# A change to a kernel

A Trainium2 kernel in Tile. Each change is traced through the code before it is run; then its result is given, and at the end why.

## The inputs

From the reference program:

~~~python
kernel_name = 'mk_conv_seq_d2_conv_nchw64_d1e6c0'
~~~

The reference program's inputs, by name, type and shape:

~~~text
x: float32 [16, 64, 128, 128]
L0_conv_lpf: float32 [7]
L1_conv_fg_w1: float32 [16, 64]
L1_conv_fg_w2: float32 [64, 16]
L1_conv_q_w: float32 [64, 64]
L1_conv_q_b: float32 [64]
L1_conv_sr1_w: float32 [64, 64, 8, 8]
L1_conv_sr1_b: float32 [64]
L1_conv_ln1_g: float32 [64]
L1_conv_ln1_b: float32 [64]
L1_conv_kv1_w: float32 [64, 128]
L1_conv_kv1_b: float32 [128]
L1_conv_sr2_w: float32 [64, 64, 16, 16]
L1_conv_sr2_b: float32 [64]
L1_conv_ln2_g: float32 [64]
L1_conv_ln2_b: float32 [64]
L1_conv_kv2_w: float32 [64, 128]
L1_conv_kv2_b: float32 [128]
L1_conv_dw_w: float32 [64, 1, 3, 3]
L1_conv_proj_w: float32 [64, 64]
L1_conv_proj_b: float32 [64]
~~~

## The kernel

This version passes the check below.

~~~python
from contextlib import ExitStack, nullcontext
import numpy as np
import concourse.bass as bass
import concourse.tile as tile
from concourse import mybir
from concourse._compat import with_exitstack
F32 = mybir.dt.float32
I32 = mybir.dt.int32
U8 = mybir.dt.uint8
AF = mybir.ActivationFunctionType
ALU = mybir.AluOpType
AX = mybir.AxisListType
PSUM = bass.MemoryType.PSUM
DRAM = bass.MemoryType.DRAM
B, C, H, W = 16, 64, 128, 128
NPIX = H * W
HALF = NPIX // 2
NH, D = 4, 16
RED = 16
NK1, NK2 = 256, 64
NK = NK1 + NK2
OUT0 = (0, 43, 85)
UPN = 91
UPT = 3 * UPN
WING = 127
SIDE = 61
MID0, MIDN, MIDU = 61, 6, 17
KY = 65
RANK = (NPIX - 1) // 2
GOAL, MISS = RANK + 9, 7
FINE = 5
BIG = 3.0e38
_CST = [
    ("ident", 128), ("ones", 128),
    ("fh", 128), ("fwc", 128), ("fws", 128), ("fwn", 128),
    ("iv1", 256), ("iv2", 256), ("ihc", 128), ("ihs", 128), ("center", 64), ("rank", 16),
]
_W1 = [
    ("ut", UPT), ("uw", WING), ("um", 32), ("dw", 2 * 64), ("dm", 4 * MIDN), ("dtp", 3 * 128), ("w1", 32), ("w2", 128),
]
_W2 = [
    ("k1", 128), ("k2", 128), ("v1", 64), ("v2", 64), ("q", 128), ("proj", 64), ("lng1", 1), ("lnb1", 1),
    ("lng2", 1), ("lnb2", 1), ("kb1", 1), ("vb1", 1), ("kb2", 1), ("vb2", 1), ("qb", 1), ("projb", 1), ("dw", 9),
    ("srb1", 1), ("srb2", 1),
]
def _cols(spec):
    at, o = {}, 0
    for n, w in spec:
        at[n] = slice(o, o + w)
        o += w
    return at, o
CST_AT, CST_N = _cols(_CST)
W1_AT, W1_N = _cols(_W1)
W2_AT, W2_N = _cols(_W2)
def _constants():
    c = np.zeros((128, CST_N), np.float64)
    i = np.arange(128)
    c[:, CST_AT["ident"]] = np.eye(128)
    c[:, CST_AT["ones"]] = 1.0
    turn = (i[:, None] * i[None, :]) % 128
    cos = np.cos(2 * np.pi * turn / 128)
    sin = np.sin(2 * np.pi * turn / 128)
    cos[turn % 64 == 32] = 0.0
    sin[turn % 64 == 0] = 0.0
    c[:, CST_AT["fh"]] = np.concatenate([cos[:, :65], -sin[:, 1:64]], 1)
    c[:, CST_AT["fwc"]] = cos / 128
    c[:, CST_AT["fws"]] = sin / 128
    c[:, CST_AT["fwn"]] = -sin / 128
    c[:, CST_AT["iv1"]] = np.concatenate([cos, sin], 1)
    c[:, CST_AT["iv2"]] = np.concatenate([-sin, cos], 1)
    fold = np.where((i == 0) | (i == 64), 1.0, 2.0)[:, None] / 128
    ihc, ihs = fold * cos, -fold * sin
    ihs[0] = ihc[64]
    c[:, CST_AT["ihc"]] = np.concatenate([ihc[:64], ihc[:64]])
    c[:, CST_AT["ihs"]] = np.concatenate([ihs[:64], ihs[:64]])
    c[:, CST_AT["rank"]] = np.arange(16)
    c[:, CST_AT["center"]] = ((i[:, None] % 64) == np.arange(C)[None, :]) - 1.0 / C
    vinit = np.zeros((128, 384), np.float32)
    for h in range(NH):
        for j in range(2):
            vinit[:, 128 * j + 32 * h + 16 : 128 * j + 32 * h + 32] = 1.0
        r, at = 64 * (h % 2), 256 + 64 * (h // 2) + 32 * (h % 2)
        vinit[r : r + 64, at + 16 : at + 32] = 1.0
    return c.astype(np.float32), vinit
@with_exitstack
def spectral_gate_attention(ctx: ExitStack, tc: tile.TileContext, x, cst, vinit, w1, w2, sr1, sr2, out):
    nc = tc.nc
    const = ctx.enter_context(tc.tile_pool(name="const", bufs=1))
    dram = ctx.enter_context(tc.tile_pool(name="dram", bufs=1, space=DRAM))
    csb = const.tile([128, CST_N], F32, name="csb")
    nc.sync.dma_start(out=csb, in_=cst)
    def cs(name, rows=128):
        return csb[0:rows, CST_AT[name]]
    ident = cs("ident")
    zd = [dram.tile([C, H, W], F32, name=f"zd{b}") for b in range(B)]
    xfd = [dram.tile([C, H, W], F32, name=f"xfd{b}") for b in range(B)]
    phase1(tc, nc, cs, ident, x, w1, dram, zd, xfd)
    phase2(tc, nc, cs, ident, vinit, w2, sr1, sr2, zd, xfd, out)
@with_exitstack
def phase1(ctx, tc, nc, cs, ident, x, w1, dram, zd, xfd):
    G = 4
    NG = C // G
    wp = ctx.enter_context(tc.tile_pool(name="p1w", bufs=1))
    big = ctx.enter_context(tc.tile_pool(name="p1big", bufs=1))
    small = ctx.enter_context(tc.tile_pool(name="p1small", bufs=1))
    st = ctx.enter_context(tc.tile_pool(name="p1s", bufs=22))
    work = ctx.enter_context(tc.tile_pool(name="p1work", bufs=2))
    io = ctx.enter_context(tc.tile_pool(name="p1io", bufs=3))
    ps2 = ctx.enter_context(tc.tile_pool(name="p1ps2", bufs=3, space=PSUM))
    ps1 = ctx.enter_context(tc.tile_pool(name="p1ps1", bufs=2, space=PSUM))
    w1s = wp.tile([128, W1_N], F32, name="w1s")
    nc.sync.dma_start(out=w1s, in_=w1)
    ut = w1s[:, W1_AT["ut"]]
    uw = w1s[:, W1_AT["uw"]]
    um = w1s[:, W1_AT["um"]]
    dw = w1s[:, W1_AT["dw"]].rearrange("p (k n) -> p k n", k=2)
    dm = w1s[:, W1_AT["dm"]]
    dtp = w1s[:, W1_AT["dtp"]].rearrange("p (j n) -> p j n", j=3)
    w1b = w1s[:, W1_AT["w1"]]
    w2b = w1s[:, W1_AT["w2"]]
    def bank(name):
        return ps1.tile([128, 512], F32, name=name, tag="b1")
    def banks(name):
        return ps2.tile([128, 2, 512], F32, name=name, tag="b2")
    shifts = {}
    def medians(b):
        xm = []
        for f in range(2):
            t = big.tile([128, HALF], F32, name=f"xm{b}_{f}", tag=f"xm{f}")
            for i in range(2):
                xv = x[b + i].rearrange("c (f h) w -> f c (h w)", f=2)
                nc.sync.dma_start(out=t[64 * i : 64 * i + 64, :], in_=xv[f])
            xm.append(t)
        def small1(name, tag, dtype=F32, bufs=None):
            return small.tile([128, 1], dtype, name=f"{name}{b}", tag=tag, bufs=bufs)
        def counts(thr, op, name):
            cs_ = []
            for f in range(2):
                hit = big.tile([128, HALF], U8, name=f"hit{b}_{name}{f}", tag="hit")
                cnt = small1(f"cnt{name}{f}_", f"cnt{f}")
                nc.vector.tensor_scalar(hit, xm[f], thr, None, op, ALU.add, accum_out=cnt)
                cs_.append(cnt)
            return cs_
        def below(key, bit):
            c0, c1 = counts(key.bitcast(F32), ALU.is_lt, f"{bit}_")
            less = small1(f"less{bit}_", "less", I32)
            nc.vector.tensor_scalar(less, c0, c1, float(RANK), ALU.add, ALU.is_gt)
            return less
        NS = 4
        L = HALF // NS
        def search(low, high):
            key = small1("key_s", "key", I32, 2)
            nc.vector.memset(key, 0)
            for bit in range(31, -1, -1):
                less = below(key, bit)
                flip = small1(f"flip{bit}_", "flip", I32)
                new = small1(f"key{bit}_", "key", I32, 2)
                if bit == 31:
                    nc.vector.tensor_scalar(flip, less, 31, 31, ALU.logical_shift_left, ALU.arith_shift_right)
                    nc.vector.tensor_scalar(new, flip, 1 << 30, None, ALU.bitwise_xor)
                else:
                    nc.vector.tensor_scalar(
                        flip, less, bit, (1 << bit) >> 1, ALU.logical_shift_left, ALU.bitwise_xor
                    )
                    nc.vector.tensor_tensor(new, key, flip, ALU.bitwise_xor)
                key = new
            nc.vector.tensor_copy(low, key.bitcast(F32))
            c0, c1 = counts(low, ALU.is_le, "le")
            same = small1("same", "less", I32)
            nc.vector.tensor_scalar(same, c0, c1, float(RANK + 2), ALU.add, ALU.is_ge)
            least = small.tile([128, 2 * NS], F32, name=f"least{b}", tag="least")
            for f in range(2):
                for s in range(NS):
                    up = big.tile([128, L], F32, name=f"up{b}_{f}{s}", tag="hit")
                    cut = xm[f][:, s * L : (s + 1) * L]
                    nc.vector.tensor_scalar(up, cut, low, BIG, ALU.is_le, ALU.mult)
                    j = NS * f + s
                    nc.vector.tensor_tensor_reduce(
                        up, up, cut, 1.0, BIG, ALU.add, ALU.min, accum_out=least[:, j : j + 1]
                    )
            nc.vector.tensor_reduce(high, least, AX.X, ALU.min)
            nc.vector.copy_predicated(high, same, low)
        def miss(thr, name, tag):
            c0, c1 = counts(thr, ALU.is_lt, name)
            d = small1(f"d{name}_", tag)
            nc.vector.tensor_scalar(d, c0, c1, float(-GOAL), ALU.add, ALU.add)
            return d
        FEW = 1024
        sums = small.tile([128, 4], F32, name=f"sums{b}", tag="sums")
        for f in range(2):
            nc.vector.tensor_reduce(sums[:, f : f + 1], xm[f][:, 0:FEW], AX.X, ALU.add)
        mean, over = small1("mean", "mean"), small1("over", "over")
        nc.vector.tensor_scalar(mean, sums[:, 0:1], sums[:, 1:2], 0.5 / FEW, ALU.add, ALU.mult)
        for f in range(2):
            hit = big.tile([128, FEW], F32, name=f"more{b}_{f}", tag="hit")
            nc.vector.tensor_scalar(
                hit, xm[f][:, 0:FEW], mean, None, ALU.max, ALU.add, accum_out=sums[:, 2 + f : 3 + f]
            )
        nc.vector.tensor_scalar(over, sums[:, 2:3], sums[:, 3:4], 0.5 / FEW, ALU.add, ALU.mult)
        nc.vector.tensor_tensor(over, over, mean, ALU.subtract)
        ta, tb = small1("ta", "ta"), small1("tb", "tb")
        nc.vector.scalar_tensor_tensor(ta, over, -0.25, mean, ALU.mult, ALU.add)
        nc.vector.scalar_tensor_tensor(tb, over, 0.25, mean, ALU.mult, ALU.add)
        da = miss(ta, "a", "da")
        yield
        db = miss(tb, "b", "db")
        yield
        for i in range(FINE):
            span, rise = small1(f"span{i}_", "span"), small1(f"rise{i}_", "rise")
            nc.vector.tensor_scalar(rise, db, da, 1.0, ALU.subtract, ALU.max)
            nc.vector.reciprocal(rise, rise)
            nc.vector.tensor_tensor(span, ta, tb, ALU.subtract)
            nc.vector.tensor_tensor(span, span, rise, ALU.mult)
            t = small1(f"t{i}_", "t")
            nc.vector.scalar_tensor_tensor(t, span, da, ta, ALU.mult, ALU.add)
            d = miss(t, f"{i}", "d")
            if i + 1 < FINE:
                for end, de, op in ((ta, da, ALU.is_le), (tb, db, ALU.is_gt)):
                    here = small1(f"here{i}_", "less", I32)
                    nc.vector.tensor_scalar(here, d, 0.0, None, op)
                    nc.vector.copy_predicated(end, here, t)
                    nc.vector.copy_predicated(de, here, d)
            yield
        cand = small.tile([128, 16 * NS], F32, name=f"cand{b}", tag="cand")
        for f in range(2):
            for s in range(NS):
                up = big.tile([128, L], F32, name=f"down{b}_{f}{s}", tag="hit")
                cut = xm[f][:, s * L : (s + 1) * L]
                nc.vector.tensor_scalar(up, cut, t, -BIG, ALU.is_ge, ALU.mult)
                nc.vector.tensor_tensor(up, up, cut, ALU.add)
                j = 8 * (NS * f + s)
                nc.vector.max(cand[:, j : j + 8], up)
            yield
        top = small.tile([128, 16], F32, name=f"top{b}", tag="top")
        rest = big.tile([128, 16 * NS], F32, name=f"rest{b}", tag="hit")
        nc.vector.max(top[:, 0:8], cand)
        nc.vector.match_replace(rest, top[:, 0:8], cand, -BIG)
        nc.vector.max(top[:, 8:16], rest)
        low, high = small1("low", "low"), small1("high", "high")
        for what, place in ((low, RANK + 1), (high, RANK + 2)):
            at_ = small1(f"at{place}_", "span")
            nc.vector.tensor_scalar(at_, d, float(GOAL - place), None, ALU.add)
            pick = small.tile([128, 16], F32, name=f"pick{b}_{place}", tag="pick")
            nc.vector.scalar_tensor_tensor(
                pick, cs("rank"), at_, top, ALU.is_equal, ALU.mult, accum_out=what
            )
        wrong, hidden = small1("wrong", "over"), small1("hidden", "rise")
        nc.vector.tensor_tensor(wrong, d, d, ALU.mult)
        nc.vector.tensor_scalar(wrong, wrong, float(MISS * MISS), None, ALU.is_gt)
        nc.vector.tensor_reduce(hidden, cand.rearrange("p (s k) -> p s k", k=8)[:, :, 7], AX.X, ALU.max)
        nc.vector.tensor_tensor(hidden, hidden, low, ALU.is_gt)
        nc.vector.tensor_tensor(wrong, wrong, hidden, ALU.max)
        line = dram.tile([128], F32, name=f"line{b}")
        nc.sync.dma_start(out=line.unsqueeze(1), in_=wrong)
        flags = big.tile([1, 128], F32, name=f"flags{b}", tag="hit")
        nc.sync.dma_start(out=flags, in_=line.unsqueeze(0))
        flag = small.tile([1, 1], I32, name=f"flag{b}", tag="flag")
        nc.vector.tensor_reduce(flag, flags, AX.X, ALU.max)
        yield
        any_ = nc.vector.value_load(flag, min_val=0, max_val=1)
        with tc.If(any_ > 0):
            search(low, high)
        hh = small1("hh", "span")
        nc.vector.tensor_scalar(hh, high, 0.5, None, ALU.mult)
        q = small1("q", "rise")
        nc.vector.scalar_tensor_tensor(q, low, 0.5, hh, ALU.mult, ALU.add)
        s = small1("s", "mean")
        nc.vector.tensor_scalar(s, q, -1.0, 0.0, ALU.mult, ALU.max)
        row = dram.tile([128], F32, name=f"row{b}")
        nc.sync.dma_start(out=row.unsqueeze(1), in_=s)
        sb = small.tile([128, 128], F32, name=f"sb{b}", tag="sb", bufs=5)
        nc.sync.dma_start(out=sb, in_=row.partition_broadcast(128))
        for i in range(2):
            shifts[b + i] = sb[:, 64 * i : 64 * i + 64]
        yield
    x4s, a_s, r_s, t4s, zs, fs, specs = {}, {}, {}, {}, {}, {}, {}
    shifted = []
    def load(b, g):
        c0 = G * g
        x4 = io.tile([128, G, W], F32, name=f"x4{b}_{g}", tag="x4")
        nc.gpsimd.dma_start(out=x4, in_=x[b, c0 : c0 + G].rearrange("c h w -> h c w"))
        shifted.append(
            nc.gpsimd.tensor_tensor(
                x4, x4, shifts[b][:, c0 : c0 + G].unsqueeze(2).to_broadcast([128, G, W]), ALU.add
            ).ins
        )
        x4s[b, g] = x4
    def up_rows(b, g, p):
        n = f"{b}_{g}{p}"
        a_ps = banks(f"aps{n}")
        for i in range(2):
            nc.tensor.matmul(a_ps[:, i, 0:UPT], x4s[b, g][:, 2 * p + i, :], ut, start=True, stop=True)
        a = work.tile([128, 2, UPT], F32, name=f"a{n}", tag="a", bufs=3)
        nc.scalar.copy(a, a_ps[:, :, 0:UPT])
        a_s[b, g, p] = a
    def up_cols(b, g, p):
        n = f"{b}_{g}{p}"
        a = a_s[b, g, p]
        r_s[b, g, p] = []
        for i in range(2):
            r_ps = banks(f"rps{n}{i}")
            for k in range(2):
                half = slice(64 * k, 64 * k + 64)
                nc.tensor.matmul(r_ps[0:WING, k, 0:UPT], uw[half], a[half, i, :], start=True, stop=True)
            r = work.tile([WING, 2, UPT], F32, name=f"r{n}{i}", tag="r", bufs=3)
            nc.scalar.activation(r, r_ps[0:WING, :, 0:UPT], AF.Relu, scale=4.0)
            r_s[b, g, p].append(r)
        if p == 0:
            return
        m_ps = bank(f"mps{n}")
        for q in range(2):
            a = a_s.pop((b, g, q))
            for i in range(2):
                s = 32 * (2 * q + i)
                nc.tensor.matmul(m_ps[s : s + 32, 0:UPT], um, a[:, i, :], start=True, stop=True)
        rm = work.tile([128, UPT], F32, name=f"rm{n}", tag="rm", bufs=1)
        nc.scalar.activation(rm, m_ps[:, 0:UPT], AF.Relu, scale=4.0)
        r_s[b, g] = rm
    def down_cols(b, g, p):
        n = f"{b}_{g}{p}"
        r = r_s.pop((b, g, p))
        if p == 0:
            t4s[b, g] = work.tile([UPN, 3, G, W], F32, name=f"t4{n}", tag="t4")
        t4 = t4s[b, g]
        t_ps = banks(f"tps{n}")
        for i in range(2):
            for j in range(3):
                for k in range(2):
                    at = 128 * j + 64 * k
                    nc.tensor.matmul(
                        t_ps[0:UPN, i, at : at + 64],
                        r[i][:, k, UPN * j : UPN * j + UPN],
                        dw[0:WING, k, :],
                        start=True,
                        stop=True,
                    )
        if p == 1:
            rm = r_s.pop((b, g))
            for j in range(3):
                nc.tensor.matmul(
                    t_ps[0:UPN, 0, 384 + 24 * j : 408 + 24 * j],
                    rm[:, UPN * j : UPN * j + UPN],
                    dm,
                    start=True,
                    stop=True,
                )
        for i in range(2):
            nc.scalar.copy(
                t4[:, :, 2 * p + i, :], t_ps[0:UPN, i, 0:384].rearrange("p (j w) -> p j w", j=3)
            )
        if p == 1:
            for j in range(3):
                nc.scalar.copy(
                    t4[:, j, :, MID0 : MID0 + MIDN],
                    t_ps[0:UPN, 0, 384 + 24 * j : 408 + 24 * j].rearrange("p (g w) -> p g w", g=G),
                )
    def down_rows(b, g):
        n = f"{b}_{g}"
        c0 = G * g
        t4 = t4s.pop((b, g))
        z_ps = bank(f"zps{n}")
        for j in range(3):
            nc.tensor.matmul(
                z_ps, dtp[0:UPN, j, :], t4[:, j].rearrange("p g w -> p (g w)"), start=(j == 0), stop=(j == 2)
            )
        z = io.tile([128, G, W], F32, name=f"z{n}", tag="z", bufs=2)
        nc.scalar.copy(z, z_ps.rearrange("p (g w) -> p g w", g=G))
        nc.gpsimd.dma_start(out=zd[b][c0 : c0 + G].rearrange("c h w -> h c w"), in_=z)
        zs[b, g] = z
    def fourier_rows(b, g):
        n = f"{b}_{g}"
        z = zs.pop((b, g))
        f_ps = bank(f"fps{n}")
        for i in range(G):
            nc.tensor.matmul(f_ps[:, 128 * i : 128 * i + 128], z[:, i, :], cs("fh"), start=True, stop=True)
        f = work.tile([128, G, 128], F32, name=f"f{n}", tag="f")
        nc.scalar.copy(f, f_ps.rearrange("p (g k) -> p g k", g=G))
        fs[b, g] = f
    def fourier_cols(b, g):
        n = f"{b}_{g}"
        f = fs.pop((b, g))
        s_ps = banks(f"sps{n}")
        sv = s_ps[:, :, 0 : G * KY].rearrange("p r (g k) -> p r g k", g=G)
        re, im = f[:, :, 0:KY], f[:, :, KY:128]
        nc.tensor.matmul(sv[:, 0], cs("fwc"), re, start=True, stop=False)
        nc.tensor.matmul(sv[:, 0, :, 1:64], cs("fws"), im, start=False, stop=True)
        nc.tensor.matmul(sv[:, 1], cs("fwn"), re, start=True, stop=False)
        nc.tensor.matmul(sv[:, 1, :, 1:64], cs("fwc"), im, start=False, stop=True)
        s = st.tile([128, 2, G, KY], F32, name=f"sp{n}", tag="sp")
        nc.scalar.copy(s, sv)
        specs[b, g] = s
    gates = {}
    def gate(b):
        mag = big.tile([128, KY, C], F32, name=f"mag{b}", tag="maggt")
        for g in range(NG):
            q1 = work.tile([128, G, KY], F32, name=f"q1{b}_{g}", tag="q1")
            nc.scalar.activation(q1, specs[b, g][:, 0], AF.Square)
            q2 = work.tile([128, G, KY], F32, name=f"q2{b}_{g}", tag="q2")
            nc.gpsimd.tensor_tensor(q2, specs[b, g][:, 1], specs[b, g][:, 1], ALU.mult)
            nc.gpsimd.tensor_tensor(q1, q1, q2, ALU.add)
            nc.scalar.activation(mag[:, :, G * g : G * g + G].rearrange("p k g -> p g k"), q1, AF.Sqrt)
            if g % 8 == 7:
                yield
        hid = big.tile([128, 2, 512], F32, name=f"hid{b}", tag="hid")
        for r in range(2):
            h_ps = bank(f"hps{b}_{r}")
            for q in range(4):
                t_ps = bank(f"mt{b}_{r}{q}")
                for i in range(4):
                    k = 2 * (16 * r + 4 * q + i)
                    nc.tensor.transpose(
                        t_ps[:, 128 * i : 128 * i + 128], mag[:, k : k + 2, :].rearrange("p k c -> p (k c)"), ident
                    )
                mt = work.tile([128, 512], F32, name=f"mts{b}_{r}{q}", tag="mt")
                nc.scalar.copy(mt, t_ps)
                nc.tensor.matmul(h_ps[32 * q : 32 * q + 32, :], w1b, mt, start=True, stop=True)
                if q == 1:
                    yield
            nc.scalar.activation(hid[:, r, :], h_ps, AF.Gelu)
            yield
        t_ps = bank(f"mtl{b}")
        nc.tensor.transpose(t_ps[0:64, 0:128], mag[:, KY - 1, :], ident)
        mt = work.tile([128, 512], F32, name=f"mtls{b}", tag="mt")
        nc.scalar.copy(mt[0:64, 0:128], t_ps[0:64, 0:128])
        h_ps = bank(f"hpsl{b}")
        nc.tensor.matmul(h_ps[0:16, 0:128], w1b[0:64, 0:16], mt[0:64, 0:128], start=True, stop=True)
        hidl = work.tile([16, 128], F32, name=f"hidl{b}", tag="hidl", bufs=1)
        nc.scalar.activation(hidl, h_ps[0:16, 0:128], AF.Gelu)
        gt = big.tile([128, C, KY], F32, name=f"gt{b}", tag="maggt")
        for r in range(2):
            for q in range(4):
                g_ps = bank(f"gps{b}_{r}{q}")
                for i in range(4):
                    nc.tensor.matmul(
                        g_ps[:, 128 * i : 128 * i + 128],
                        hid[32 * q : 32 * q + 32, r, 128 * i : 128 * i + 128],
                        w2b[32 * q : 32 * q + 32, :],
                        start=True,
                        stop=True,
                    )
                k = 8 * (4 * r + q)
                nc.scalar.activation(
                    gt[:, :, k : k + 8].rearrange("p c k -> p k c"),
                    g_ps.rearrange("p (k c) -> p k c", c=C),
                    AF.Sigmoid,
                )
            yield
        g_ps = bank(f"gpsl{b}")
        nc.tensor.matmul(g_ps[:, 0:64], hidl, w2b[0:16, 0:64], start=True, stop=True)
        nc.scalar.activation(gt[:, :, KY - 1], g_ps[:, 0:64], AF.Sigmoid)
        gates[b] = gt
        yield
    bts = {}
    def open_gate(b, g):
        s = specs[b, g]
        c0 = G * g
        gg = gates[b][:, c0 : c0 + G, :]
        nc.gpsimd.tensor_scalar(gg, gg, 1.0, None, ALU.add)
        for r in range(2):
            nc.gpsimd.tensor_tensor(s[:, r], s[:, r], gg, ALU.mult)
        nc.gpsimd.tensor_tensor(s[:, 0, :, 0], s[:, 0, :, 0], s[:, 1, :, KY - 1], ALU.subtract)
        nc.gpsimd.tensor_tensor(s[:, 1, :, 0], s[:, 1, :, 0], s[:, 0, :, KY - 1], ALU.add)
    def inverse_cols(b, g):
        n = f"{b}_{g}"
        s = specs.pop((b, g))
        b_ps = bank(f"bps{n}")
        for q in range(2):
            for r in range(2):
                for i in range(2):
                    nc.tensor.matmul(
                        b_ps[64 * i : 64 * i + 64, 256 * q : 256 * q + 256],
                        s[:, r, 2 * q + i, 0:64],
                        cs("iv2" if r else "iv1"),
                        start=(r == 0),
                        stop=(r == 1),
                    )
        bt = work.tile([128, 2, 2, W], F32, name=f"bt{n}", tag="bt")
        nc.scalar.copy(bt, b_ps.rearrange("p (q r w) -> p r q w", q=2, r=2))
        bts[b, g] = bt
    def inverse_rows(b, g):
        n = f"{b}_{g}"
        c0 = G * g
        bt = bts.pop((b, g))
        o_ps = banks(f"ops{n}")
        for r in range(2):
            for i in range(2):
                half = slice(64 * i, 64 * i + 64)
                nc.tensor.matmul(
                    o_ps[:, i, 0:256],
                    cs("ihs" if r else "ihc")[half],
                    bt[half, r].rearrange("p q w -> p (q w)"),
                    start=(r == 0),
                    stop=(r == 1),
                )
        xf = io.tile([128, G, W], F32, name=f"xf{n}", tag="xf", bufs=2)
        nc.scalar.copy(
            xf.rearrange("p (q i) w -> p i q w", i=2), o_ps[:, :, 0:256].rearrange("p i (q w) -> p i q w", q=2)
        )
        nc.gpsimd.dma_start(out=xfd[b][c0 : c0 + G].rearrange("c h w -> h c w"), in_=xf)
    U = 2 * NG
    FIRST = 14
    def at(u):
        return (u // U, (u % U) // 2, u % 2) if 0 <= u < B * U else None
    for _ in medians(0):
        pass
    load(0, 0)
    up_rows(0, 0, 0)
    running, net = None, None
    for u in range(B * U + FIRST + NG + 2):
        b, v = u // U, u % U
        if v == 0 and b % 2 == 0 and b + 2 < B:
            running = medians(b + 2)
        if running is not None and (u % 2 == 0 or v > U - 4):
            next(running, None)
        if v % 2 == 0 and at(u + 2):
            load(*at(u + 2)[:2])
        if v == 5 and 1 <= b <= B:
            net = gate(b - 1)
        if net is not None:
            next(net, None)
        w = u - FIRST - U
        for k, stage in ((-1, open_gate), (0, inverse_cols), (1, inverse_rows)):
            q = w - k
            if q >= 0 and q % U < NG and q // U < B:
                with tc.issue_after(shifted[-1]) if k < 0 else nullcontext():
                    stage(q // U, q % U)
        if at(u + 1):
            up_rows(*at(u + 1))
        if at(u):
            up_cols(*at(u))
        if at(u - 1):
            down_cols(*at(u - 1))
        for k, stage in ((3, down_rows), (4, fourier_rows), (5, fourier_cols)):
            if (u - k) % 2 == 0 and at(u - k):
                stage(*at(u - k)[:2])
@with_exitstack
def phase2(ctx, tc, nc, cs, ident, vinit, w2, sr1, sr2, zd, xfd, out):
    N = 512
    wp = ctx.enter_context(tc.tile_pool(name="p2w", bufs=1))
    kvp = ctx.enter_context(tc.tile_pool(name="p2kv", bufs=2))
    ks = ctx.enter_context(tc.tile_pool(name="p2ks", bufs=1))
    sm = ctx.enter_context(tc.tile_pool(name="p2small", bufs=2))
    io = ctx.enter_context(tc.tile_pool(name="p2io", bufs=3))
    pp = ctx.enter_context(tc.tile_pool(name="p2p", bufs=6))
    pss = ctx.enter_context(tc.tile_pool(name="p2pss", bufs=3, space=PSUM))
    psm = ctx.enter_context(tc.tile_pool(name="p2psm", bufs=1, space=PSUM))
    psa = ctx.enter_context(tc.tile_pool(name="p2psa", bufs=1, space=PSUM))
    w2s = wp.tile([128, W2_N], F32, name="w2s")
    nc.sync.dma_start(out=w2s, in_=w2)
    s1 = wp.tile([128, 4, 8, C], F32, name="s1")
    nc.sync.dma_start(out=s1, in_=sr1)
    s2 = wp.tile([128, 8, 16, C], F32, name="s2")
    nc.sync.dma_start(out=s2, in_=sr2)
    vbs, nms = [], []
    for i in range(3):
        vb = wp.tile([128, 384], F32, name=f"vb{i}", tag=f"vb{i}")
        nc.sync.dma_start(out=vb, in_=vinit)
        vbs.append(vb)
    for i in range(2):
        nm = wp.tile([128, 32], F32, name=f"nm{i}", tag=f"nm{i}")
        nc.gpsimd.memset(nm, 0.0)
        nms.append(nm)
    eps = wp.tile([128, 1], F32, name="eps")
    nc.vector.memset(eps, 1e-5)
    def wt(name, rows=64):
        return w2s[0:rows, W2_AT[name]]
    wq = wt("q", 128)
    qb = wt("qb", 128)
    projw = wt("proj", 128)
    projb = wt("projb", 128)
    dw = wt("dw")
    def misc(name):
        return psm.tile([128, 512], F32, name=name, tag="m")
    def pair(name):
        return pss.tile([128, 2, 512], F32, name=name, tag="s")
    xps = {}
    def load_images(b):
        xp = kvp.tile([128, 2, H // 2, W], F32, name=f"xp{b}", tag="xp", bufs=1)
        xps[b] = xp
        for i in range(2):
            v = xfd[b + i].rearrange("c (r y) w -> y c r w", y=2)
            for y in range(2):
                for r in range(0, H // 2, 16):
                    nc.sync.dma_start(out=xp[64 * y : 64 * y + 64, i, r : r + 16], in_=v[y][:, r : r + 16])
                    yield
    c1, c2 = slice(0, NK1), slice(NK1, NK)
    def keys_values(b, xp):
        kgs = [kvp.tile([128, NK], F32, name=f"kg{b + i}", tag="kg", bufs=3) for i in range(2)]
        vts = [ks.tile([64, NK + NK2], F32, name=f"vt{b + i}", tag=f"vt{i}") for i in range(2)]
        for s, wgt, size, cols in (("1", s1, 16, c1), ("2", s2, 8, c2)):
            stride, m = H // size, size * size
            n = f"{b}_{s}"
            c_ps = misc(f"cp{n}")
            src = xp.rearrange("p i (a d) (e f) -> p i a d e f", d=stride // 2, f=stride)
            taps = [(d, f) for d in range(stride // 2) for f in range(stride)]
            for j in range(0, len(taps), 2):
                for y in range(2):
                    d, f = taps[j + y]
                    nc.tensor.matmul(
                        c_ps[64 * y : 64 * y + 64, 0 : 2 * m],
                        wgt[:, d, f, :],
                        src[:, :, :, d, :, f],
                        start=(j == 0),
                        stop=(j + 2 == len(taps)),
                    )
            xs = ks.tile([128, 2 * m], F32, name=f"xs{n}", tag="xs")
            nc.vector.tensor_scalar(xs, c_ps[:, 0 : 2 * m], wt("srb" + s, 128), None, ALU.add)
            n_ps = misc(f"center{n}")
            nc.tensor.matmul(n_ps[0:64, 0 : 2 * m], cs("center"), xs, start=True, stop=True)
            xc = ks.tile([64, 2 * m], F32, name=f"xc{n}", tag="xc")
            nc.vector.tensor_copy(xc, n_ps[0:64, 0 : 2 * m])
            sq = ks.tile([64, 2 * m], F32, name=f"sq{n}", tag="sq")
            nc.vector.tensor_tensor(sq, xc, xc, ALU.mult)
            q_ps = misc(f"var{n}")
            nc.tensor.matmul(q_ps[0:64, 0 : 2 * m], cs("ones", 64)[:, 0:64], sq, start=True, stop=True)
            sd = ks.tile([64, 2 * m], F32, name=f"sd{n}", tag="sd")
            nc.scalar.activation(sd, q_ps[0:64, 0 : 2 * m], AF.Sqrt, scale=1.0 / C, bias=eps[0:64])
            nc.vector.reciprocal(sd, sd)
            nc.vector.tensor_tensor(xc, xc, sd, ALU.mult)
            yt = ks.tile([64, 2 * m], F32, name=f"yt{n}", tag="yt")
            nc.vector.tensor_scalar(yt, xc, wt("lng" + s), wt("lnb" + s), ALU.mult, ALU.add)
            k_ps = misc(f"kp{n}")
            nc.tensor.matmul(k_ps[:, 0 : 2 * m], wt("k" + s), yt, start=True, stop=True)
            for i in range(2):
                nc.vector.tensor_scalar(
                    kgs[i][:, cols], k_ps[:, m * i : m * i + m], wt("kb" + s, 128), D**-0.5, ALU.add, ALU.mult
                )
            v_ps = misc(f"vp{n}")
            nc.tensor.matmul(v_ps[0:64, 0 : 2 * m], wt("v" + s), yt, start=True, stop=True)
            pads = []
            for i in range(2):
                pad = ks.tile([64, size + 2, size + 2], F32, name=f"pad{n}{i}", tag=f"pad{size}", bufs=2)
                nc.gpsimd.memset(pad, 0.0)
                nc.vector.tensor_scalar(
                    pad[:, 1 : size + 1, 1 : size + 1],
                    v_ps[0:64, m * i : m * i + m].rearrange("p (a e) -> p a e", a=size),
                    wt("vb" + s),
                    None,
                    ALU.add,
                )
                pads.append(pad)
            for i in range(2):
                o = vts[i][:, cols].rearrange("p (a e) -> p a e", a=size)
                for tap in range(9):
                    src = pads[i][:, tap // 3 : tap // 3 + size, tap % 3 : tap % 3 + size]
                    w = dw[:, tap : tap + 1]
                    if tap == 0:
                        nc.vector.tensor_scalar(o, src, w, None, ALU.mult)
                    else:
                        nc.vector.scalar_tensor_tensor(o, src, w, o, ALU.mult, ALU.add)
        for i in range(2):
            vt = vts[i]
            nc.vector.tensor_copy(vt[:, NK : NK + NK2], vt[:, c2])
            t_ps = misc(f"vtp{b + i}")
            for j in range(3):
                nc.tensor.transpose(
                    t_ps[:, 64 * j : 64 * j + 64], vt[:, 128 * j : 128 * j + 128], ident[0:64, 0:64]
                )
            vb = vbs[(b + i) % 3]
            nc.scalar.copy(
                vb[:, 0:256].rearrange("p (a r) -> p a r", r=32)[:, :, 0:D],
                t_ps[:, 0:128].rearrange("p (a d) -> p a d", d=D),
            )
            for e in range(2):
                r = slice(64 * e, 64 * e + 64)
                nc.scalar.copy(
                    vb[r, 256:384].rearrange("p (a r) -> p a r", r=64)[:, :, 32 * e : 32 * e + D],
                    t_ps[r, 128:192].rearrange("p (a i d) -> p a i d", i=2, d=D)[:, :, e],
                )
            kv[b + i] = kgs[i], vb
    xas, zrs, qs, ops, nts, avs = {}, {}, {}, {}, {}, {}
    last = {}
    def ordered(op, *args, **kw):
        engine = op.__self__
        with tc.issue_after(last[engine]) if engine in last else nullcontext():
            last[engine] = op(*args, **kw).ins
    def product(*args, **kw):
        ordered(nc.tensor.matmul, *args, **kw)
    def load_part(tiles, tag, src, b, p):
        cut = slice(p * N, (p + 1) * N)
        t = io.tile([128, N], F32, name=f"{tag}{b}_{p}", tag=tag)
        v = src[b].rearrange("c (f h) w -> f c (h w)", f=2)
        for f in range(2):
            nc.sync.dma_start(out=t[64 * f : 64 * f + 64, :], in_=v[f][:, cut])
        tiles[b, p] = t
    def queries(b, p):
        xa = xas.pop((b, p))
        q_ps = pair(f"qp{b}_{p}")
        for f in range(2):
            r = slice(64 * f, 64 * f + 64)
            product(q_ps[:, f, :], wq[r], xa[r], start=True, stop=True)
        for f in range(2):
            q = sm.tile([128, N], F32, name=f"q{b}_{p}_{f}", tag="q", bufs=6)
            nc.scalar.activation(q, q_ps[:, f, :], AF.Identity, bias=qb)
            qs[b, p, f] = q
    count = [0]
    def maxima(b, p, f):
        n = f"{b}_{p}_{f}"
        q, kg = qs[b, p, f], kv[b][0]
        nm = nms[count[0] % 2]
        count[0] += 1
        left = [list(range(4)), list(range(4))]
        def some(g):
            qb_ = left[g].pop(0)
            cols = slice(128 * qb_, 128 * qb_ + 128)
            m_ps = pair(f"ma{n}{qb_}{g}")
            for i in range(2):
                r = slice(32 * (2 * g + i), 32 * (2 * g + i) + 32)
                product(m_ps[:, i, 0:NK], q[r, cols], kg[r, :], start=True, stop=True)
            ordered(
                nc.vector.tensor_reduce,
                nm[:, 8 * g + qb_ : 8 * g + qb_ + 5 : 4], m_ps[:, :, 0:NK], AX.X, ALU.max, negate=True,
            )
            if left[0] or left[1]:
                return
            nt = sm.tile([128, 32], F32, name=f"nt{n}", tag="nt")
            ordered(nc.vector.transpose, nt, nm)
            rows = q.rearrange("(h r) (a s j) -> r s h a j", r=32, s=4, j=32)[D]
            for s in range(4):
                nc.sync.dma_start(out=rows[s], in_=nt[32 * s : 32 * s + 16, :])
        return some
    class Block:
        def __init__(self, b, p, f):
            self.at, self.n, self.es = (b, p, f), f"{b}_{p}_{f}", []
        def scores(self, k):
            kg, qt = kv[self.at[0]][0], qs[self.at]
            s_ps = pair(f"ss{self.n}{k}")
            if k < 4:
                at = 128 * (k // 2)
                for i in range(2):
                    h = 2 * (k % 2) + i
                    r = slice(32 * h, 32 * h + 32)
                    product(s_ps[:, i, :], kg[r, at : at + 128], qt[r, :], start=True, stop=True)
            else:
                for i in range(2):
                    for g in range(2):
                        h = 2 * g + i
                        r = slice(32 * h, 32 * h + 32)
                        product(s_ps[64 * i : 64 * i + 64, g, :], kg[r, NK1:NK], qt[r, :], start=True, stop=True)
                qs.pop(self.at)
            e = pp.tile([128, 2, N], F32, name=f"e{self.n}{k}", tag="e")
            nc.scalar.activation(e, s_ps, AF.Exp)
            self.es.append(e)
        def values(self, j):
            vb = kv[self.at[0]][1]
            if j == 0:
                self.av = psa.tile([128, N], F32, name=f"av{self.n}", tag="av")
            av = self.av
            if j < 2:
                for h in range(NH):
                    at = 128 * j + 32 * h
                    product(
                        av[32 * h : 32 * h + 32, :], vb[:, at : at + 32], self.es[2 * j + h // 2][:, h % 2, :],
                        start=(j == 0), stop=(j == 1),
                    )
            else:
                for g in range(2):
                    at = 256 + 64 * g
                    product(
                        av[64 * g : 64 * g + 64, :], vb[:, at : at + 64], self.es[4][:, g, :], start=False, stop=True,
                        skip_group_check=True,
                    )
        def divide(self):
            n = self.n
            at = sm.tile([128, N // 32, 32], F32, name=f"at{n}", tag="at")
            ordered(nc.vector.transpose, at.rearrange("p a r -> p (a r)"), self.av)
            yield
            rd = sm.tile([128, N // 32], F32, name=f"rd{n}", tag="rd")
            ordered(nc.vector.reciprocal, rd, at[:, :, D])
            yield
            ordered(
                nc.vector.tensor_tensor,
                at[:, :, 0:D], at[:, :, 0:D], rd.unsqueeze(2).to_broadcast([128, N // 32, D]), ALU.mult,
            )
            yield
            on = sm.tile([128, N], F32, name=f"on{n}", tag="on", bufs=4)
            ordered(nc.vector.transpose, on, at.rearrange("p a r -> p (a r)"))
            ops[self.at] = on
    def project(b, p):
        o_ps = misc(f"pj{b}_{p}")
        for f in range(2):
            product(o_ps[64 * f : 64 * f + 64, :], projw, ops.pop((b, p, f)), start=True, stop=True)
        cut = slice(p * N, (p + 1) * N)
        ot = io.tile([128, N], F32, name=f"ot{b}_{p}", tag="ot")
        ordered(nc.vector.scalar_tensor_tensor, ot, o_ps, projb, zrs.pop((b, p)), ALU.add, ALU.add)
        ov = out[b].rearrange("c (f h) w -> f c (h w)", f=2)
        for h in range(2):
            nc.gpsimd.dma_start(out=ov[h][:, cut], in_=ot[64 * h : 64 * h + 64, :])
    NP = HALF // N
    blocks = [(b, p, f) for b in range(B) for p in range(NP) for f in range(2)]
    kv = {}
    images = load_images(0)
    for _ in images:
        pass
    keys_values(0, xps[0])
    ORDER = "S0 M1 P M1 M0 V1p S1 M0 M0 V2p M1 S2 M1 V0 M0 S3 S4".split()
    def nothing(g):
        pass
    for p in range(3):
        load_part(xas, "xa", xfd, 0, p)
    for p in range(2):
        queries(0, p)
    for i in range(2):
        some = maxima(*blocks[i])
        for g in (1, 0) * 4:
            some(g)
    before, tail = None, iter(())
    for i in range(len(blocks) + 1):
        b, p, f = blocks[i] if i < len(blocks) else (B, 0, 0)
        if f == 0 and i < len(blocks):
            if p == 0 and b % 2 == 0 and b + 2 < B:
                images = load_images(b + 2)
            if p == NP // 2 and b % 2 == 1 and b + 1 < B:
                keys_values(b + 1, xps[b + 1])
            if i + 6 < len(blocks):
                load_part(xas, "xa", xfd, *blocks[i + 6][:2])
            load_part(zrs, "zr", zd, b, p)
        next(images, None)
        this = Block(b, p, f) if i < len(blocks) else None
        some = maxima(*blocks[i + 2]) if i + 2 < len(blocks) else nothing
        for what in ORDER:
            if what[0] == "V" and what[-1] == "p":
                if before is not None:
                    before.values(int(what[1]))
                    if what[1] == "2":
                        tail = before.divide()
                        next(tail)
            elif what[0] == "M":
                some(int(what[1]))
                next(tail, None)
            elif what == "P" and f == 0 and i + 4 < len(blocks):
                queries(*blocks[i + 4][:2])
            elif what == "P" and f == 1 and i > 2:
                project(*blocks[i - 2][:2])
            elif this is not None and what[0] == "S":
                this.scores(int(what[1]))
            elif this is not None and what[0] == "V":
                this.values(int(what[1]))
        before = this
    for _ in tail:
        pass
    project(*blocks[-1][:2])
def kernel(**inputs):
    import concourse.bacc as bacc
    from concourse.bass_utils import run_bass_kernel_spmd
    a = {k.replace("L0_conv_", "").replace("L1_conv_", ""): np.asarray(v) for k, v in inputs.items()}
    cst, vinit = _constants()
    lpf = a["lpf"]
    w1 = np.zeros((128, W1_N), np.float32)
    up = np.zeros((H, 2 * H + 6), np.float32)
    down = np.zeros((UPN, 43), np.float32)
    for k in range(7):
        up[np.arange(H), 2 * np.arange(H) + k] = lpf[k]
        down[2 * np.arange(43) + k, np.arange(43)] = lpf[6 - k]
        for i in range(2):
            at = W1_AT["dw"].start + 64 * i + 3 * i
            w1[2 * np.arange(SIDE) + k, at + np.arange(SIDE)] = lpf[6 - k]
        for i in range(4):
            at = W1_AT["dm"].start + MIDN * i
            w1[32 * i + 2 * np.arange(MIDN) + k, at + np.arange(MIDN)] = lpf[6 - k]
    o = W1_AT["ut"].start
    for j in range(3):
        w1[:, o + UPN * j : o + UPN * j + UPN] = up[:, 2 * OUT0[j] : 2 * OUT0[j] + UPN]
        skip = int(j == 2)
        at = W1_AT["dtp"].start + 128 * j + OUT0[j]
        w1[0:UPN, at + skip : at + 43] = down[:, skip:43]
    o = W1_AT["uw"].start
    w1[0:64, o : o + WING] = up[0:64, 0:WING]
    w1[64:128, o : o + WING] = up[64:128, 2 * H + 5 - WING : 2 * H + 5]
    o = W1_AT["um"].start
    w1[:, o : o + MIDU] = up[:, 2 * MID0 : 2 * MID0 + MIDU]
    f1, f2 = a["fg_w1"].T, a["fg_w2"].T
    for i in range(2):
        at = W1_AT["w1"].start + RED * i
        w1[C * i : C * i + C, at : at + RED] = f1
        for q in range(4):
            at = W1_AT["w2"].start + C * i
            w1[32 * q + RED * i : 32 * q + RED * i + RED, at : at + C] = f2
    w2 = np.zeros((128, W2_N), np.float32)
    for h in range(NH):
        c, r = slice(D * h, D * h + D), slice(32 * h, 32 * h + D)
        for s in ("1", "2"):
            w2[0:64, W2_AT["k" + s]][:, r] = a[f"kv{s}_w"][:, 0:64][:, c]
            w2[r, W2_AT["kb" + s].start] = a[f"kv{s}_b"][0:64][c]
            w2[32 * h + D, W2_AT["kb" + s].start] = D**0.5
        for i in range(2):
            w2[64 * i : 64 * i + 64, W2_AT["q"]][:, r] = a["q_w"][:, c]
        w2[r, W2_AT["qb"].start] = a["q_b"][c]
        w2[r, W2_AT["proj"]] = a["proj_w"][c]
    for s in ("1", "2"):
        w2[0:64, W2_AT["lng" + s].start] = a[f"ln{s}_g"]
        w2[0:64, W2_AT["lnb" + s].start] = a[f"ln{s}_b"]
        w2[0:64, W2_AT["v" + s]] = a[f"kv{s}_w"][:, 64:128]
        w2[0:64, W2_AT["vb" + s].start] = a[f"kv{s}_b"][64:128]
        w2[0:64, W2_AT["srb" + s].start] = a[f"sr{s}_b"]
    w2[:, W2_AT["projb"].start] = np.concatenate([a["proj_b"], a["proj_b"]])
    w2[0:64, W2_AT["dw"]] = a["dw_w"].reshape(64, 9)
    sr = []
    for s, k in (("1", 8), ("2", 16)):
        w = a[f"sr{s}_w"].reshape(C, C, k // 2, 2, k).transpose(3, 1, 2, 4, 0)
        sr.append(np.ascontiguousarray(w.reshape(2 * C, k // 2, k, C)))
    arrays = {
        "x": np.ascontiguousarray(a["x"]), "cst": cst, "vinit": vinit,
        "w1": w1, "w2": w2, "sr1": sr[0], "sr2": sr[1],
    }
    nc = bacc.Bacc("TRN2", target_bir_lowering=False, num_devices=1)
    args = [
        nc.dram_tensor(n, v.shape, mybir.dt.from_np(v.dtype), kind="ExternalInput").ap() for n, v in arrays.items()
    ]
    res = nc.dram_tensor("result", (B, C, H, W), F32, kind="ExternalOutput").ap()
    with tile.TileContext(nc) as tc:
        spectral_gate_attention(tc, *args, res)
    r = run_bass_kernel_spmd(nc, [arrays], core_ids=[0])
    return r.results[0]["result"]
~~~

## The check

Each version is built for the chip and then run in the instruction-level simulator with its race detector on. The run must end, and the outputs must be finite and agree with the reference within bounds. A version can fail by a data race, a semaphore race, a deadlock, NaN or inf, wrong values, a read of memory that it has not written, or a refusal by the build. The simulator fills memory that was never written with NaN and refuses most reads of bytes that still belong to an earlier tile. Tile gives a tile its slot at its first write; tiles of one tag take their slots in the order in which the code first writes them, while other ready work may be reordered; a deadlock over slots is found when the kernel is built.

## Change 1, to the kernel above

~~~diff
--- before.py
+++ after.py
@@ -21,7 +21,7 @@
 NK = NK1 + NK2
 OUT0 = (0, 43, 85)
 UPN = 91
-UPT = 3 * UPN
+UPT = 262
 WING = 127
 SIDE = 61
 MID0, MIDN, MIDU = 61, 6, 17
@@ -299,9 +299,10 @@
         r_s[b, g, p] = []
         for i in range(2):
             r_ps = banks(f"rps{n}{i}")
-            for k in range(2):
-                half = slice(64 * k, 64 * k + 64)
-                nc.tensor.matmul(r_ps[0:WING, k, 0:UPT], uw[half], a[half, i, :], start=True, stop=True)
+            for c in (slice(0, 64), slice(64, WING)):
+                for k in range(2):
+                    half = slice(64 * k, 64 * k + 64)
+                    nc.tensor.matmul(r_ps[c, k, 0:UPT], uw[half, c], a[half, i, :], start=True, stop=True)
             r = work.tile([WING, 2, UPT], F32, name=f"r{n}{i}", tag="r", bufs=3)
             nc.scalar.activation(r, r_ps[0:WING, :, 0:UPT], AF.Relu, scale=4.0)
             r_s[b, g, p].append(r)
@@ -329,7 +330,7 @@
                     at = 128 * j + 64 * k
                     nc.tensor.matmul(
                         t_ps[0:UPN, i, at : at + 64],
-                        r[i][:, k, UPN * j : UPN * j + UPN],
+                        r[i][:, k, 2 * OUT0[j] : 2 * OUT0[j] + UPN],
                         dw[0:WING, k, :],
                         start=True,
                         stop=True,
@@ -339,7 +340,7 @@
             for j in range(3):
                 nc.tensor.matmul(
                     t_ps[0:UPN, 0, 384 + 24 * j : 408 + 24 * j],
-                    rm[:, UPN * j : UPN * j + UPN],
+                    rm[:, 2 * OUT0[j] : 2 * OUT0[j] + UPN],
                     dm,
                     start=True,
                     stop=True,
@@ -359,10 +360,13 @@
         c0 = G * g
         t4 = t4s.pop((b, g))
         z_ps = bank(f"zps{n}")
-        for j in range(3):
-            nc.tensor.matmul(
-                z_ps, dtp[0:UPN, j, :], t4[:, j].rearrange("p g w -> p (g w)"), start=(j == 0), stop=(j == 2)
-            )
+        for k in range(2):
+            for i in range(2):
+                rows = slice(64 * i, 64 * i + 64)
+                nc.tensor.matmul(
+                    z_ps[rows, :], dtp[0:UPN, i + k, rows], t4[:, i + k].rearrange("p g w -> p (g w)"),
+                    start=(k == 0), stop=(k == 1),
+                )
         z = io.tile([128, G, W], F32, name=f"z{n}", tag="z", bufs=2)
         nc.scalar.copy(z, z_ps.rearrange("p (g w) -> p g w", g=G))
         nc.gpsimd.dma_start(out=zd[b][c0 : c0 + G].rearrange("c h w -> h c w"), in_=z)
@@ -404,17 +408,21 @@
         hid = big.tile([128, 2, 512], F32, name=f"hid{b}", tag="hid")
         for r in range(2):
             h_ps = bank(f"hps{b}_{r}")
-            for q in range(4):
-                t_ps = bank(f"mt{b}_{r}{q}")
-                for i in range(4):
-                    k = 2 * (16 * r + 4 * q + i)
-                    nc.tensor.transpose(
-                        t_ps[:, 128 * i : 128 * i + 128], mag[:, k : k + 2, :].rearrange("p k c -> p (k c)"), ident
-                    )
-                mt = work.tile([128, 512], F32, name=f"mts{b}_{r}{q}", tag="mt")
-                nc.scalar.copy(mt, t_ps)
-                nc.tensor.matmul(h_ps[32 * q : 32 * q + 32, :], w1b, mt, start=True, stop=True)
-                if q == 1:
+            for q0 in (0, 2):
+                mts = []
+                for q in (q0, q0 + 1):
+                    t_ps = bank(f"mt{b}_{r}{q}")
+                    for i in range(4):
+                        k = 2 * (16 * r + 4 * q + i)
+                        nc.tensor.transpose(
+                            t_ps[:, 128 * i : 128 * i + 128], mag[:, k : k + 2, :].rearrange("p k c -> p (k c)"), ident
+                        )
+                    mt = work.tile([128, 512], F32, name=f"mts{b}_{r}{q}", tag="mt")
+                    nc.scalar.copy(mt, t_ps)
+                    mts.append(mt)
+                for q in (q0, q0 + 1):
+                    nc.tensor.matmul(h_ps[32 * q : 32 * q + 32, :], w1b, mts[q - q0], start=True, stop=True)
+                if q0 == 0:
                     yield
             nc.scalar.activation(hid[:, r, :], h_ps, AF.Gelu)
             yield
@@ -428,20 +436,21 @@
         nc.scalar.activation(hidl, h_ps[0:16, 0:128], AF.Gelu)
         gt = big.tile([128, C, KY], F32, name=f"gt{b}", tag="maggt")
         for r in range(2):
-            for q in range(4):
-                g_ps = bank(f"gps{b}_{r}{q}")
+            for q0 in (0, 2):
+                g_ps = banks(f"gps{b}_{r}{q0}")
                 for i in range(4):
-                    nc.tensor.matmul(
-                        g_ps[:, 128 * i : 128 * i + 128],
-                        hid[32 * q : 32 * q + 32, r, 128 * i : 128 * i + 128],
-                        w2b[32 * q : 32 * q + 32, :],
-                        start=True,
-                        stop=True,
-                    )
-                k = 8 * (4 * r + q)
+                    for q in (q0, q0 + 1):
+                        nc.tensor.matmul(
+                            g_ps[:, q - q0, 128 * i : 128 * i + 128],
+                            hid[32 * q : 32 * q + 32, r, 128 * i : 128 * i + 128],
+                            w2b[32 * q : 32 * q + 32, :],
+                            start=True,
+                            stop=True,
+                        )
+                k = 8 * (4 * r + q0)
                 nc.scalar.activation(
-                    gt[:, :, k : k + 8].rearrange("p c k -> p k c"),
-                    g_ps.rearrange("p (k c) -> p k c", c=C),
+                    gt[:, :, k : k + 16].rearrange("p c k -> p k c"),
+                    g_ps.rearrange("p q (k c) -> p (q k) c", c=C),
                     AF.Sigmoid,
                 )
             yield
@@ -858,9 +867,8 @@
         for i in range(4):
             at = W1_AT["dm"].start + MIDN * i
             w1[32 * i + 2 * np.arange(MIDN) + k, at + np.arange(MIDN)] = lpf[6 - k]
-    o = W1_AT["ut"].start
+    w1[:, W1_AT["ut"]] = up
     for j in range(3):
-        w1[:, o + UPN * j : o + UPN * j + UPN] = up[:, 2 * OUT0[j] : 2 * OUT0[j] + UPN]
         skip = int(j == 2)
         at = W1_AT["dtp"].start + 128 * j + OUT0[j]
         w1[0:UPN, at + skip : at + 43] = down[:, skip:43]
~~~

### Trace

1. The hunks, in order.
 - `UPT` goes from 273 to 262. This sets the width of `ut` in `w1s`, of `a`, `r` and `rm`, and of the PSUM reads `0:UPT`.
 - `up_cols`: each of two matmuls into `r_ps` (tag b2) is split by output partitions, `c` = 0:64 and 64:127.
 - `down_cols`: slices of `r` and `rm` start at `2 * OUT0[j]` instead of `UPN * j`.
 - `down_rows`: three full-height accumulating matmuls into `z_ps` (tag b1) become four half-height ones.
 - `gate`, first part: two `mt` tiles (b1) are transposed and copied before their two `h_ps` matmuls.
 - `gate`, second part: `g_ps` moves from b1 to a two-bank b2 tile, with one Sigmoid per 16 k.
 - Host: `w1[:, W1_AT["ut"]] = up` replaces the packed copies.

2. Host data. `up` is `np.zeros((H, 2 * H + 6))`, so 128 x 262, and the slice is 262 wide, so the shapes agree. `up` is complete by then, since the `k` loop that fills it ends earlier. The removed `o = W1_AT["ut"].start` served only the removed line, because `o = W1_AT["uw"].start` follows before the next use. `_W1` uses `UPT` by name, so all offsets shift together. The largest filled column is 2*127+6 = 260, and column 261 is zero but written. Closed.

3. Slices of the unpacked width. Starts are 0, 86 and 170, with ends at 91, 177 and 261, all within 262. Block j used to hold `up[:, 2*OUT0[j] : +91]`. The same columns now sit in place, and both the column pass and Relu act on each column alone. `r[i][:, k, 170:261]` therefore holds what `r[i][:, k, 182:273]` held. The same goes for `rm`, from `m_ps[:, 0:262]`. One output fits a bank, since 262 fp32 is 1048 bytes. The tiles shrink, so SBUF space does not grow.

4. `up_cols` matmuls: `nc.tensor.matmul(r_ps[c, k, 0:UPT], uw[half, c], a[half, i, :], ...)`. In order: (c 0:64, k=0, K rows 0:64, bank 0), (0:64, k=1, rows 64:128, bank 1), (64:127, k=0, bank 0), (64:127, k=1, bank 1).
 Can two row tiles meet in one bank? The Trainium skill's PSUM page says different row tiles may not write one bank together, while different column tiles may. Row tile 0 always writes bank 0 of the tile and row tile 64 always bank 1. The neighbours in a bank differ by column tile only. No collision.

5. Operands of the same matmuls. `uw[half, 64:127]` has 63 columns and the output has partitions 64 to 126, also 63. The output starts at 64 and the operands start at 0 or 64, both among the allowed 0/32/64/96. Each needs a 64 x 64 tile at (0,0), (64,0), (0,64) or (64,64). 63 columns round up to the two quadrants from 64, inside the array. The Relu reads 0:127, and the two `c` pieces cover exactly those. Partition 127 is not read. Each piece has `start=True`, which clears only its own quadrants' bits. Closed.

6. `down_rows` coverage. `dtp` block j has nonzero columns `at + skip : at + 43`: j=0 gives 0..42, j=1 gives 43..85, j=2 gives 86..127. Rows 0:64 now sum j = 0 and 1 (i=0, k=0,1). That covers 0..42 and 43..63, and j=2 gives zero there. Rows 64:128 sum j = 1 and 2: 64..85 and 86..127, where j=0 is zero. Only zero terms were dropped. The columns `dtp[0:UPN, i + k, rows]` match output rows `rows`, 64 by 64.

7. Accumulation in `z_ps`. Order: (k0,i0) start, (k0,i1) start, (k1,i0) add, (k1,i1) add. Does the second start erase the first group's bits before its add? By the PSUM page a start clears the bank only over the written quadrants. i=0 writes quadrants 0 and 1, i=1 writes 2 and 3. The groups do not share a quadrant, so (k1,i0) finds its bits set and adds. Both groups read from partition 0 with K=91, one row tile, so no row-tile clash. The convolution in `keys_values` interleaves two halves of `c_ps` likewise, so the group check takes this form. The copy reads `z_ps` after all four.

8. `gate`, first part: slots of b1 (two). First writes: mt0 takes A, mt1 takes B, then `h_ps` at its first matmul. Is there a cycle? The copies of mt0 and mt1 need only SBUF `mt` slots (`bufs=2`). Those are free once the previous pair's matmuls are done, so A is released and `h_ps` takes it. Then mt2 takes B, is copied and released, and mt3 takes B. mts2 needs mts0 released by the q=0 matmul, which precedes it in code. `h_ps` holds one slot across the yield, as before. In between, `z_ps` and `m_ps` each need one slot at a time. For r=1 the Gelu of r=0 has released its slot. No cycle.

9. Contents of the same part. `mts[q - q0]` gives index 0 and 1 for q0=0, and 0 and 1 again for q0=2. `h_ps[32q:32q+32]` covers all four quadrants before the Gelu. The yield count per r is unchanged: one after q0=0, one after Gelu.

10. When `gates[b]` is set. The generator starts at v=5: two mag yields (5,6), four for r (7..10), two for gt (11,12), and the final segment at 13. `open_gate` for the first group runs where w = -1, so v=13, after `next(net, None)` in that iteration. Set in time.

11. `g_ps` banks. `g_ps[:, q - q0, 128*i : ...]` with K=32 at row tile 32q: q=0 to bank 0, q=1 to bank 1, and for q0=2 rows 64 and 96 to banks 0 and 1 of a new tile. No bank sees two row tiles. A reused slot waits for its old reader, so old matmuls are done. Every matmul is its own start/stop group and nothing accumulates, so cleared bits do not matter.

12. b2 slots (three). A `g_ps` waits for its Sigmoid, which writes `gt` (tag maggt, one slot), which waits for `mag`'s last reader, the transpose into `mtl`. That needs b1 only. Does another b2 holder wait on `gt`? `s_ps` waits for an `sp` slot, 22 of them. At v=11 the count is 16+4 = 20 and at v=13 it is 21. At v=14 `inverse_cols` releases one. No `s_ps` ahead of a `g_ps` waits on that gate. `r_ps` waits for an `r` slot freed by `down_cols`, whose `t_ps` comes next in b2 order, ahead of any later `g_ps`, with slots left. No cycle.

13. The Sigmoid. Input `"p q (k c) -> p (q k) c"`: q step 512 equals 8*64, so the merge is regular, shape [128,16,64]. Output `gt[:, :, k : k + 16]` turned is [128,16,64]. k = 8*(4r+q0) gives 0, 16, 32, 48, and bank 1 lands at k+8, where q0+1 landed before. Index 64 is written by the `gpsl` line. All 65 are covered. Scalar reads of two banks at once already occur in `nc.scalar.copy(a, a_ps[:, :, 0:UPT])`.

14. Weighing. No fault was found in data, bits, banks or slots. The riskiest new access is the interleaved accumulation in `z_ps`, closed by `rows = slice(64 * i, 64 * i + 64)` keeping the groups in separate quadrants. Next is `g_ps` in b2, closed by the order of first writes in step 12. The forecast is a pass.

Verdict before the run: it passes the check (chance of passing: 94 in 100).

### Result

The version passed the check. It also gave the right result on a Trainium2 chip.

## Why change 1 passed

A near version failed with a data race:

~~~text
PsumBankConflict: PSUM bank conflict (core 0): PE WRITE(zps0_0_960) and the earlier PE WRITE(zps0_0_960) both use PSUM bank 6, partitions 0-31, and nothing orders them: the earlier instruction is PE instruction #79 and engine PE is only synchronized with PE instructions through #56. PSUM collision: two Tensor Engine matmuls from different row tiles (stationary operands at SBUF partitions 0 and 32, tiling mode 32x128) write the same PSUM bank quadrant (partitions 0-127 and 0-127) without ordering. The PE array runs different row tiles of one tiling mode concurrently; on trn2 this is NRT error 1004 (PSUM_COLLISION) at 4 or more fp32 columns per matmul and silently wrong sums at 1-2 columns.
[cut]
~~~

From that version to this one (the hunks that bear on the fault; 8 others are left out):

~~~diff
--- before.py
+++ after.py
@@ -116,5 +116,5 @@
     dw = w1s[:, W1_AT["dw"]].rearrange("p (k n) -> p k n", k=2)
     dm = w1s[:, W1_AT["dm"]]
-    dr = w1s[:, W1_AT["dr"]]
+    dtp = w1s[:, W1_AT["dtp"]].rearrange("p (j n) -> p j n", j=3)
     w1b = w1s[:, W1_AT["w1"]]
     w2b = w1s[:, W1_AT["w2"]]
@@ -321,63 +322,50 @@
         r = r_s.pop((b, g, p))
         if p == 0:
-            t4s[b, g] = (
-                work.tile([WING, 2, G, W], F32, name=f"t4{n}", tag="t4"),
-                work.tile([128, W], F32, name=f"tm{n}", tag="tm"),
-            )
-        t4, tm = t4s[b, g]
+            t4s[b, g] = work.tile([UPN, 3, G, W], F32, name=f"t4{n}", tag="t4")
+        t4 = t4s[b, g]
         t_ps = banks(f"tps{n}")
         for i in range(2):
-            for j in range(2):
+            for j in range(3):
                 for k in range(2):
                     at = 128 * j + 64 * k
                     nc.tensor.matmul(
-                        t_ps[0:WING, i, at : at + 64], r[i][:, k, WINGS[j]], dw[0:WING, k, :], start=True, stop=True
+                        t_ps[0:UPN, i, at : at + 64],
+                        r[i][:, k, 2 * OUT0[j] : 2 * OUT0[j] + UPN],
+                        dw[0:WING, k, :],
+                        start=True,
+                        stop=True,
                     )
-        strips = [slice(32 * s, 32 * s + 32) for s in range(4)]
-        for k in range(2):
-            for i in range(2):
-                nc.tensor.matmul(
-                    t_ps[strips[2 * p + i], 1, 256 + 64 * k : 320 + 64 * k],
-                    r[i][:, k, BETWEEN], dw[0:WING, k, :], start=True, stop=True,
-                )
         if p == 1:
             rm = r_s.pop((b, g))
-            for j in range(2):
+            for j in range(3):
                 nc.tensor.matmul(
-                    t_ps[0:WING, 0, 256 + 24 * j : 280 + 24 * j], rm[:, WINGS[j]], dm, start=True, stop=True
+                    t_ps[0:UPN, 0, 384 + 24 * j : 408 + 24 * j],
+                    rm[:, 2 * OUT0[j] : 2 * OUT0[j] + UPN],
+                    dm,
+                    start=True,
+                    stop=True,
                 )
-            for s in range(4):
-                nc.tensor.matmul(
-                    t_ps[strips[s], 1, 384 : 384 + MIDN],
-                    rm[strips[s], BETWEEN], dm[strips[s], MIDN * s : MIDN * s + MIDN], start=True, stop=True,
-                )
-        half = slice(64 * p, 64 * p + 64)
         for i in range(2):
             nc.scalar.copy(
-                t4[:, :, 2 * p + i, :], t_ps[0:WING, i, 0:256].rearrange("p (j w) -> p j w", j=2)
+                t4[:, :, 2 * p + i, :], t_ps[0:UPN, i, 0:384].rearrange("p (j w) -> p j w", j=3)
             )
-        nc.vector.tensor_copy(tm[half], t_ps[half, 1, 256:384])
         if p == 1:
-            for j in range(2):
-                nc.vector.tensor_copy(
+            for j in range(3):
+                nc.scalar.copy(
                     t4[:, j, :, MID0 : MID0 + MIDN],
-                    t_ps[0:WING, 0, 256 + 24 * j : 280 + 24 * j].rearrange("p (g w) -> p g w", g=G),
+                    t_ps[0:UPN, 0, 384 + 24 * j : 408 + 24 * j].rearrange("p (g w) -> p g w", g=G),
                 )
-            nc.vector.tensor_copy(tm[:, MID0 : MID0 + MIDN], t_ps[:, 1, 384 : 384 + MIDN])
     def down_rows(b, g):
         n = f"{b}_{g}"
         c0 = G * g
-        t4, tm = t4s.pop((b, g))
+        t4 = t4s.pop((b, g))
         z_ps = bank(f"zps{n}")
-        for j in range(2):
-            nc.tensor.matmul(
-                z_ps[64 * j : 64 * j + 64, :], dw[0:WING, j, :], t4[:, j].rearrange("p g w -> p (g w)"),
-                start=True, stop=False,
-            )
-        for s in range(G):
-            strip = slice(32 * s, 32 * s + 32)
-            nc.tensor.matmul(
-                z_ps[:, 128 * s : 128 * s + 128], dr[strip], tm[strip], start=False, stop=True, skip_group_check=True
-            )
+        for k in range(2):
+            for i in range(2):
+                rows = slice(64 * i, 64 * i + 64)
+                nc.tensor.matmul(
+                    z_ps[rows, :], dtp[0:UPN, i + k, rows], t4[:, i + k].rearrange("p g w -> p (g w)"),
+                    start=(k == 0), stop=(k == 1),
+                )
         z = io.tile([128, G, W], F32, name=f"z{n}", tag="z", bufs=2)
         nc.scalar.copy(z, z_ps.rearrange("p (g w) -> p g w", g=G))
@@ -873,6 +868,9 @@
             at = W1_AT["dm"].start + MIDN * i
             w1[32 * i + 2 * np.arange(MIDN) + k, at + np.arange(MIDN)] = lpf[6 - k]
-            w1[32 * i + 2 * np.arange(MIDN) + k, W1_AT["dr"].start + MID0 + np.arange(MIDN)] = lpf[6 - k]
     w1[:, W1_AT["ut"]] = up
+    for j in range(3):
+        skip = int(j == 2)
+        at = W1_AT["dtp"].start + 128 * j + OUT0[j]
+        w1[0:UPN, at + skip : at + 43] = down[:, skip:43]
     o = W1_AT["uw"].start
     w1[0:64, o : o + WING] = up[0:64, 0:WING]
~~~

The easiest place to break is the rewritten `down_rows`. Four matmuls write one bank, `z_ps`, in the order (k0,i0), (k0,i1), (k1,i0), (k1,i1). Each contracts over `dtp[0:UPN, i + k, rows]`, 91 rows from partition 0, so all four use the same row tile. `rows = slice(64 * i, 64 * i + 64)` puts the two open groups on different quadrants. The Trainium skill's PSUM page says a start clears bits only in the quadrants written, so the second `start` leaves the first partial sum intact. The dropped products meet only zero columns of `dtp`.

The near version added the middle strip to the same `z_ps` through `dr[strip], tm[strip]`, with `strip = slice(32 * s, 32 * s + 32)`. Those are four row tiles, each writing all 128 partitions of the bank. The message names stationary operands at partitions 0 and 32 in mode 32x128, so the pair is likely s=0 and s=1. Disjoint columns do not help. The rule comes from the message, and the PSUM page agrees: different row tiles may not write one bank at the same time.

The new `g_ps` does alternate row tiles, but `g_ps[:, q - q0, ...]` gives each of the two its own bank. The run and the chip both gave the right result.

The trace in hindsight. The forecast was right. Step 7 decided it: K=91 from partition 0 is one row tile, and the two groups of `z_ps` share no quadrant. Step 6 supports it with the coverage 0..42, 43..85 and 86..127. Steps 4 and 11 put the same row-tile question to `r_ps` and `g_ps`, and both closings hold. Recounted: 262 fp32 is 1048 bytes, the highest filled column is 260, `gates` is set at v=13, and the spectra held are 20 at v=11 and 21 at v=13 of 22. The result settles the slot questions of steps 8 and 12, since the build found no deadlock. No step rested on left-out lines.

To carry over. When matmuls into one PSUM tile are split or packed, list for each the start partition and height of its contraction, its bank and its output quadrants. Different row tiles of one tiling mode need different banks, different quadrants or an ordering between them, and interleaved accumulation groups in one bank that each begin with a `start` need different quadrants.
